# A change to a kernel

A Trainium2 kernel in raw Bass. Each change is traced through the code before it is run; then its result is given, and at the end why.

## The inputs

The reference program's inputs, by name, type and shape:

~~~text
x: float32 [128, 64, 128]
ctx_1024: float32 [128, 64, 128]
mask_BxSxS2_ik1: int32 [128, 64, 64]
L0_attn_Wqkv_w: float32 [384, 128]
L0_attn_Wqkv_b: float32 [384]
L0_attn_out_w: float32 [128, 128]
L0_attn_out_b: float32 [128]
L0_attn_distance_decay: float32 [1]
L0_xattn_Wq: float32 [128, 128]
L0_xattn_bq: float32 [128]
L0_xattn_Wk: float32 [32, 128]
L0_xattn_bk: float32 [32]
L0_xattn_Wv: float32 [32, 128]
L0_xattn_bv: float32 [32]
L0_xattn_Wo: float32 [128, 128]
L0_xattn_bo: float32 [128]
L0_xattn_ln_g: float32 [128]
L0_xattn_ln_b: float32 [128]
L0_ffn_router_w: float32 [8, 128]
L0_ffn_router_b: float32 [8]
L0_ffn_W: float32 [8, 128, 256]
L0_ffn_V: float32 [8, 128, 256]
L0_ffn_W_out: float32 [8, 256, 128]
L1_attn_Wq: float32 [128, 1024]
L1_attn_Wk: float32 [128, 1024]
L1_attn_Wv: float32 [128, 1024]
L1_attn_Wo: float32 [1024, 128]
L1_attn_bo: float32 [128]
L1_xattn_w_cq: float32 [128]
L1_xattn_b_cq: float32 []
L1_xattn_w_c: float32 [128]
L1_xattn_b_c: float32 []
L1_xattn_w_q: float32 [128]
L1_xattn_b_q: float32 []
L1_xattn_W_l: float32 [128, 512]
L1_xattn_b_l: float32 [128]
L1_ffn_wr: float32 [128, 8]
L1_ffn_br: float32 [8]
L1_ffn_w1: float32 [8, 128, 512]
L1_ffn_b1: float32 [8, 512]
L1_ffn_w2: float32 [8, 512, 128]
L1_ffn_b2: float32 [8, 128]
~~~

## The kernel

This version passes the check below. Parts that the changes do not touch are left out, as marked.

~~~python
from contextlib import ExitStack, contextmanager
import numpy as np
import concourse.bass as bass
from concourse import mybir
F32 = mybir.dt.float32
BF16 = mybir.dt.bfloat16
I32 = mybir.dt.int32
U32 = mybir.dt.uint32
ALU = mybir.AluOpType
ACT = mybir.ActivationFunctionType
AX = mybir.AxisListType
P = 128
SEQ = 64
LN_EPS = 1e-5
RSQRT_BITS = float(0x5F3759DF)
NEG = -1e30
H0, D0 = 16, 8
GRP = 4
# ... lines 19 to 21 left out
PAIRS = 8
UNROLL = 4
GROUP = 4
PEEL = 8
class Kept:
    def __init__(self, tiles):
        self.tiles = tiles
# ... lines 29 to 42 left out
def pipeline(eng, tiles, step, lag, unroll=UNROLL, peel=PEEL):
    body = (tiles - peel) // unroll
    for i in range(peel):
        step(i, i % unroll)
    with eng.Fori(0, body) as j:
        for u in range(unroll):
            step(j * unroll + (peel + u), u)
    for i in range(peel + body * unroll, tiles + lag):
        step(i, i % unroll)
def late(t, n):
    return not isinstance(t, int) or t >= n
def has(t, tiles):
    return not isinstance(t, int) or 0 <= t < tiles
def bc(ap, axis, n):
    return ap.unsqueeze(axis).to_broadcast([*ap.shape[:axis], n, *ap.shape[axis:]])
def keep_with_stats(dve, row, kept, st, mv, kept_mv, t, st_ready, mv_ready, mv_kept):
    dve.bn_stats(st, row).then_inc(st_ready, 1)
    dve.wait_ge(st_ready, t + 1)
    dve.tensor_scalar(kept, row, 1.0, None, ALU.mult)
    dve.bn_aggr(mv, st).then_inc(mv_ready, 1)
    dve.wait_ge(mv_ready, t + 1)
    dve.tensor_scalar(kept_mv, mv, 1.0, None, ALU.mult).then_inc(mv_kept, 1)
# ... lines 65 to 68 left out
class LoadedStats:
    def __init__(self, dve, k, st, sems, half, loaded):
        self.dve, self.k, self.st, self.loaded = dve, k, st, loaded
        self.st_ready, self.mv_ready, self.newton = sems
        self.count = k.tiles // GROUP // 2
        self.first = half * self.count
    def step(self, n):
        dve, k = self.dve, self.k
        if n < self.count:
# ... lines 78 to 82 left out
            op.then_inc(self.st_ready, 1)
        if n:
            dve.wait_ge(self.st_ready, n)
            for m in range(GROUP):
                op = dve.bn_aggr(k.mean_var[:, (self.first + n - 1) * GROUP + m], self.st[:, (n - 1) % 2, m])
            op.then_inc(self.mv_ready, 1)
        if n == self.count:
            tiles = slice(self.first * GROUP, (self.first + self.count) * GROUP)
            dve.wait_ge(self.mv_ready, self.count)
# ... lines 92 to 98 left out
class GroupStats:
    def __init__(self, dve, tiles, row, all_stats, st, mv, st_ready, mv_ready, mv_kept):
        self.dve, self.groups, self.row, self.all_stats, self.st, self.mv = dve, tiles // GROUP, row, all_stats, st, mv
        self.st_ready, self.mv_ready, self.mv_kept = st_ready, mv_ready, mv_kept
    def by_row(self, g, v):
        for n in range(GROUP):
            op = self.dve.bn_stats(self.st[:, v, n], self.row[:, v, n])
        op.then_inc(self.st_ready, 1)
    def keep_and_aggregate(self, made, v):
        kept = made - 1
        if has(made, self.groups):
            self.dve.wait_ge(self.st_ready, made + 1)
            if late(made, 2):
                self.dve.wait_ge(self.mv_kept, made - 1)
        if has(kept, self.groups):
            self.dve.wait_ge(self.mv_ready, kept + 1)
            self.dve.tensor_scalar(self.all_stats[:, group(kept)], self.mv[:, 1 - v], 1.0, None, ALU.mult)\
                .then_inc(self.mv_kept, 1)
        if has(made, self.groups):
            for n in range(GROUP):
                op = self.dve.bn_aggr(self.mv[:, v, n], self.st[:, v, n])
            op.then_inc(self.mv_ready, 1)
def layer_norm_scales(dve, k, mean_var, scale, shift, newton):
    tiles = mean_var.shape[1]
    ve, square = k.ln_var[:, 0:tiles], k.ln_square[:, 0:tiles]
    count = [0]
    def op(instruction):
        count[0] += 1
        instruction.then_inc(newton, 1)
        dve.wait_ge(newton, count[0])
    op(dve.tensor_scalar(ve, mean_var[:, :, 1], LN_EPS, None, ALU.add))
    op(dve.tensor_scalar(scale.bitcast(I32), ve.bitcast(I32), -0.5, RSQRT_BITS, ALU.mult, ALU.add))
    for _ in range(3):
        op(dve.tensor_tensor(square, scale, scale, ALU.mult))
# ... lines 133 to 140 stand in the diff
    with ExitStack() as c:
        def sb(n, shape, dt=F32):
            return c.enter_context(nc.sbuf_tensor(f"{name}_{n}", shape, dt))
        def ps(n, shape):
            return c.enter_context(nc.psum_tensor(f"{name}_{n}", shape, F32))
        new_sem = c.enter_context(stage_semaphores(nc))
        def sem(n):
# ... lines 148 to 158 stand in the diff
        rec = sb("rec", [P, 2, H0])
        o_sb = sb("o", [P, 2, H0, D0])
# ... lines 161 to 207 stand in the diff
        def _(sp):
            if not cross:
                sp.dma_start(k.mask_in[:], k.in_mask.rearrange("n p s -> p n s")).then_inc(mask_loaded, 16)
                issue_loads(sp, k.later_loads, later_loaded)
                sp.wait_ge(later_loaded, 16 * len(k.later_loads))
# ... lines 213 to 219 stand in the diff
        def _(pool):
            pool.memset(vbd[:], 0.0).then_inc(setup, 1)
            pool.wait_ge(setup, 1)
            pool.memset(vbd[0:SEQ, :, :, :, 0, D0:D0 + 1], 1.0)
# ... lines 224 to 302 stand in the diff
                                       start=True, stop=True)
                mm.then_inc(o_made, 1)
            def o_transpose(t, v):
                pe.wait_ge(o_ready, t + 1)
                if late(t, 1):
                    pe.wait_ge(x_added, t)
                pe.transpose(ot_ps, o_sb[:, v % 2].rearrange("p h d -> p (h d)"), k.ident[:]).then_inc(ot_made, 1)
            def out_project(t, v):
# ... lines 311 to 422 stand in the diff
        def sb(n, shape, dt=F32):
            return c.enter_context(nc.sbuf_tensor(f"xp_{n}", shape, dt))
        new_sem = c.enter_context(stage_semaphores(nc))
        def sem(n):
            return new_sem(f"xp_{n}")
        ROWS = [P, 2, GROUP, P]
        on, ot, xb, row = sb("on", ROWS), sb("ot", ROWS), sb("xb", ROWS), sb("row", ROWS)
        st = sb("st", [P, 2, GROUP, 6])
        mv = sb("mv", [P, 2, GROUP, 2])
# ... lines 432 to 434 left out
        on_ready, ot_made, ot_ready, y_made = sem("on_ready"), sem("ot_made"), sem("ot_ready"), sem("y_made")
        newton = sem("newton")
        xb_ready, x_added, row_kept = sem("xb_ready"), sem("x_added"), sem("row_kept")
        stored = [sem(f"stored{n}") for n in range(2)]
        st_ready, mv_ready, mv_kept = sem("st_ready"), sem("mv_ready"), sem("mv_kept")
# ... lines 440 to 442 left out
        def _(pool):
            pool.memset(zero_row[:], 0.0).then_inc(zeroed, 1)
            def step(g, u):
                if late(g, 2):
                    pool.wait_ge(x_added, g - 1)
                pool.tensor_tensor(xb[:, u], k.x_res[:, group(g)], bc(k.x_bo[:], 1, GROUP), ALU.add).then_inc(xb_ready, 1)
            group_pipeline(pool, NT, step, 0)
        @block.tensor
        def _(pe):
            def step(i, u):
                if has(i, NT // GROUP):
                    pe.wait_ge(on_ready, i + 1)
                    if late(i, 2):
                        pe.wait_ge(ot_ready, i - 1)
                    for n in range(GROUP):
                        mm = pe.transpose(ps_t[u][:, n], on[:, u, n], k.ident[:])
                    mm.then_inc(ot_made, 1)
                g, v = i - 1, 1 - u
                if has(g, NT // GROUP):
                    pe.wait_ge(ot_ready, g + 1)
                    if late(g, 2):
                        pe.wait_ge(x_added, g - 1)
                    for n in range(GROUP):
                        mm = pe.matmul(ps_y[v][:, n], ot[:, v, n], k.x_wo[:], start=True, stop=True)
                    mm.then_inc(y_made, 1)
            group_pipeline(pe, NT, step, 1)
        @block.scalar
        def _(act):
            def step(i, u):
                if has(i, NT // GROUP):
                    act.wait_ge(ot_made, i + 1)
# ... lines 474 to 521 left out
def set_up(nc, k):
    NT = k.tiles
    with ExitStack() as c:
        new_sem = c.enter_context(stage_semaphores(nc))
        def sem(n):
            return new_sem(f"su_{n}")
# ... lines 528 to 531 left out
        st = c.enter_context(nc.sbuf_tensor("su_st", [P, 2, GROUP, 6], F32))
        loaded, dd_loaded = sem("loaded"), sem("dd_loaded")
        newton = sem("newton")
        dd_ready, dec, st_ready, mv_ready = sem("dd_ready"), sem("dec"), sem("st_ready"), sem("mv_ready")
# ... lines 536 to 559 left out
def router(nc, k, name, weight, bias, xn_dram, x_copy_dram):
    NT = k.tiles
    NG = NT // GROUP
    with ExitStack() as c:
        def sb(n, shape, dt=F32):
            return c.enter_context(nc.sbuf_tensor(f"{name}_{n}", shape, dt))
        new_sem = c.enter_context(stage_semaphores(nc))
        def sem(n):
            return new_sem(f"{name}_{n}")
        BUFS = 4
        xn = sb("xn", [P, BUFS, GROUP, P])
        xt = sb("xt", [P, BUFS, GROUP, P])
# ... lines 572 to 575 left out
        xn_ready, xt_made, xt_ready = sem("xn_ready"), sem("xt_made"), sem("xt_ready")
# ... lines 577 to 650 left out
def chosen_slots(nc, k, name, top, slots, w_slot):
    NT = k.tiles
    NS = slots
    with ExitStack() as c:
        def sb(n, shape, dt=F32):
            return c.enter_context(nc.sbuf_tensor(f"{name}_{n}", shape, dt))
        new_sem = c.enter_context(stage_semaphores(nc))
        def sem(n):
            return new_sem(f"{name}_{n}")
# ... lines 660 to 662 left out
        first = sb("first", [P, NT])
# ... lines 664 to 674 left out
        part = sb("part", [P, 2, top, NT])
        zeros = sb("zeros", [P, NT])
# ... lines 677 to 695 left out
        done = sem("done")
# ... lines 697 to 731 left out
            def op(instruction):
                count[0] += 1
                instruction.then_inc(done, 1)
                dve.wait_ge(done, count[0])
# ... lines 736 to 823 left out
    NT = k.tiles
    with ExitStack() as c:
        def sb(n, shape, dt=F32):
            return c.enter_context(nc.sbuf_tensor(f"m0_{n}", shape, dt))
        new_sem = c.enter_context(stage_semaphores(nc))
        def sem(n):
            return new_sem(f"m0_{n}")
# ... lines 831 to 836 left out
        st = sb("st", [P, 2, GROUP, 6])
# ... lines 838 to 841 left out
        xt_made, xt_ready, h_made, gate_ready = sem("xt_made"), sem("xt_ready"), sem("h_made"), sem("gate_ready")
        hid_ready, y_made, y_ready = sem("hid_ready"), sem("y_made"), sem("y_ready")
        newton = sem("newton")
        st_ready, mv_ready = sem("st_ready"), sem("mv_ready")
# ... lines 846 to 938 left out
def wide_head_attention(nc, k):
    NT = k.tiles
    HALF = D1 // 2
    scale = float(D1) ** -0.5
    with ExitStack() as c:
        def sb(n, shape, dt=F32):
            return c.enter_context(nc.sbuf_tensor(f"wa_{n}", shape, dt))
        def ps(n, shape):
            return c.enter_context(nc.psum_tensor(f"wa_{n}", shape, F32))
        new_sem = c.enter_context(stage_semaphores(nc))
        def sem(n):
            return new_sem(f"wa_{n}")
        xn = sb("xn", [P, 2, P])
        xt = sb("xt", [P, 2, P])
        rot = [sb(f"rot{n}", [P, H1, 2, HALF]) for n in range(2)]
        cross = [sb(f"cross{n}", [P, H1, 2, HALF]) for n in range(2)]
        qt = sb("qt", [P, 2, PAIRS, P])
        kbd = sb("kbd", [P, 2, PAIRS, 2, P])
        vbd = sb("vbd", [P, 4, 2, PAIRS, 2, D1])
        sd = sb("sd", [P, 4, H1, SEQ])
        mx = sb("mx", [P, 4, H1])
        total = sb("total", [P, 2, H1])
        rec = sb("rec", [P, 2, H1])
        pt = sb("pt", [P, 2, PAIRS, P])
        o_sb = sb("o", [P, 2, H1, D1])
        ot = sb("ot", [P, 2, PAIRS, P])
        xb = sb("xb", [P, 2, P])
        row = sb("row", [P, 2, P])
        st = sb("st", [P, 2, 6])
        rest_st = sb("rest_st", [P, 2, GROUP, 6])
        mv = sb("mv", [P, 2, 2])
        ps_p = ps("ps_p", [P, 2, 512])
        ps_t = ps("ps_t", [P, PAIRS, P])
        ps_s = ps("ps_s", [P, H1, SEQ])
        ps_o = ps("ps_o", [P, 2, 512])
        newton = sem("newton")
        rest_sums, rest_ready, rest_newton = sem("rest_sums"), sem("rest_ready"), sem("rest_newton")
        setup = sem("setup")
        xn_ready, xt_made, xt_ready = sem("xn_ready"), sem("xt_made"), sem("xt_ready")
        qk_made = [sem("q_made"), sem("k_made")]
# ... lines 979 to 982 left out
        v_made, v_ready = sem("v_made"), sem("v_ready")
        s_made, mx_ready, s_taken, p_ready = sem("s_made"), sem("mx_ready"), sem("s_taken"), sem("p_ready")
        sub_ready = sem("sub_ready")
        total_ready, rec_ready = sem("total_ready"), sem("rec_ready")
        pt_made, pt_ready = sem("pt_made"), sem("pt_ready")
        o_made, o_ready, ot_made, ot_ready = sem("o_made"), sem("o_ready"), sem("ot_made"), sem("ot_ready")
        y_made, xb_ready, x_added = sem("y_made"), sem("xb_ready"), sem("x_added")
        st_ready, mv_ready, mv_kept = sem("st_ready"), sem("mv_ready"), sem("mv_kept")
        TURNS = [("o", 4, ot_ready), ("q", 1, qk_t_ready[0]), ("p", 3, pt_ready),
# ... lines 992 to 1008 left out
                def stage(t, v):
                    pool.wait_ge(crossed[n], t + 1)
                    pool.tensor_tensor(rot[n][:], rot[n][:], cross[n][:], ALU.add).then_inc(rotated[n], 1)
# ... lines 1012 to 1031 left out
                def stage(i, t, v):
                    if n == 0:
                        pe.wait_ge(xt_ready, t + 1)
                        if late(t, 1):
                            pe.wait_ge(v_ready, t)
                    else:
                        pe.wait_ge(crossed[0], t + 1)
                    weight = (k.l1_wq, k.l1_wk)[n]
                    for half in range(2):
                        mm = pe.matmul(ps_p[:, half], xt[:, v % 2], weight[:, half * 512:(half + 1) * 512],
                                       start=True, stop=True)
                    mm.then_inc(qk_made[n], 1)
# ... lines 1044 to 1052 left out
                def stage(i, t, v):
                    pe.wait_ge(rotated[n], t + 1)
                    wait_for_turn(pe, "qk"[n], i)
                    flat = rot[n][:].rearrange("p (n h) s d -> p n (h s d)", h=2)
                    for m in range(PAIRS):
                        mm = pe.transpose(ps_t[:, m], flat[:, m], k.ident[:])
                    mm.then_inc(qk_t_made[n], 1)
# ... lines 1060 to 1157 left out
            def normalise(t, v):
                if late(t, 2):
                    dve.wait_ge(xt_made, t - 1)
                dve.tensor_scalar(xn[:, v % 2], k.x_res[:, t], k.ln_scale[:, bass.ds(t, 1)], k.ln_shift[:, bass.ds(t, 1)],
                                  ALU.mult, ALU.add).then_inc(xn_ready, 1)
            def rotate(n):
                def stage(t, v):
                    dve.wait_ge(qk_made[n], t + 1)
                    if late(t, 1):
                        dve.wait_ge(qk_t_made[n], t)
                    src = ps_p[:].rearrange("p b (h s d) -> p (b h) s d", s=2, d=HALF)
                    dve.tensor_tensor(rot[n][:].rearrange("p h s d -> p (h s) d"), src.rearrange("p h s d -> p (h s) d"),
                                      bc(k.cos[:], 1, 2 * H1), ALU.mult)
                    dve.tensor_tensor(cross[n][:, :, 0], src[:, :, 1], bc(k.neg_sin[:], 1, H1), ALU.mult)
                    dve.tensor_tensor(cross[n][:, :, 1], src[:, :, 0], bc(k.sin[:], 1, H1), ALU.mult)\
                        .then_inc(crossed[n], 1)
# ... lines 1174 to 1219 left out
def context_scores(nc, k):
    NT = k.tiles
    NG = NT // GROUP
    with ExitStack() as c:
        def sb(n, shape, dt=F32):
            return c.enter_context(nc.sbuf_tensor(f"cs_{n}", shape, dt))
        new_sem = c.enter_context(stage_semaphores(nc))
        def sem(n):
            return new_sem(f"cs_{n}")
        ROWS = [P, 2, GROUP, P]
        xn, prod, att, e = sb("xn", ROWS), sb("prod", ROWS), sb("att", ROWS), sb("e", ROWS)
        cs = sb("cs", ROWS)
        ctx_t = sb("ctx_t", ROWS)
        COLUMN = [P, 2, GROUP]
        own = sb("own", COLUMN)
        neg_mx, total, rec = sb("neg_mx", COLUMN), sb("total", COLUMN), sb("rec", COLUMN)
        ps_x = [c.enter_context(nc.psum_tensor(f"cs_x{n}", [P, GROUP, P], F32)) for n in range(2)]
        ps_s = [c.enter_context(nc.psum_tensor(f"cs_s{n}", [P, GROUP, P], F32)) for n in range(2)]
        ps_a = [c.enter_context(nc.psum_tensor(f"cs_a{n}", [P, GROUP, P], F32)) for n in range(2)]
        ctx_loaded = [sem(f"ctx_loaded{n}") for n in range(2)]
        xn_ready, prod_ready, own_ready, xt_made = sem("xn_ready"), sem("prod_ready"), sem("own_ready"), sem("xt_made")
        cs_ready, s_made, mx_ready, e_ready = sem("cs_ready"), sem("s_made"), sem("mx_ready"), sem("e_ready")
        rec_ready, att_ready, at_made, at_ready = sem("rec_ready"), sem("att_ready"), sem("at_made"), sem("at_ready")
# ... lines 1243 to 1352 left out
def token_weights(nc, k):
    NT = k.tiles
    with ExitStack() as c:
        def sb(n, shape):
            return c.enter_context(nc.sbuf_tensor(f"tw_{n}", shape, F32))
        new_sem = c.enter_context(stage_semaphores(nc))
        def sem(n):
            return new_sem(f"tw_{n}")
        e = sb("e", [NT, 2, SEQ])
        mx = sb("mx", [NT, 2])
        rec = sb("rec", [NT, 2])
        ps_m = c.enter_context(nc.psum_tensor("tw_m", [P, 512], F32))
        ps_w = c.enter_context(nc.psum_tensor("tw_w", [P, 512], F32))
        m_made, sub_ready, e_ready, w_ready, w_made, op_done = (sem(n) for n in ("m_made", "sub_ready", "e_ready", "w_ready",
                                                                              "w_made", "op_done"))
# ... lines 1368 to 1393 left out
def context_mix(nc, k):
    NT = k.tiles
    NG = NT // GROUP
    with ExitStack() as c:
        def sb(n, shape, dt=F32):
            return c.enter_context(nc.sbuf_tensor(f"cm_{n}", shape, dt))
        new_sem = c.enter_context(stage_semaphores(nc))
        def sem(n):
            return new_sem(f"cm_{n}")
        ROWS = [P, 2, GROUP, P]
        ctx, xn, xb, row = sb("ctx", ROWS), sb("xn", ROWS), sb("xb", ROWS), sb("row", ROWS)
        wb = sb("wb", ROWS)
        feat = sb("feat", [P, 2, 4, GROUP, P])
        st = sb("st", [P, 2, GROUP, 6])
        mv = sb("mv", [P, 2, GROUP, 2])
        ps_x, ps_c, ps_q, ps_z = ([c.enter_context(nc.psum_tensor(f"cm_{q}{n}", [P, GROUP, P], F32)) for n in range(2)]
                                  for q in "xcqz")
        ctx_loaded = [sem(f"ctx_loaded{n}") for n in range(2)]
        xn_ready, wb_ready, xt_made, c_ready = sem("xn_ready"), sem("wb_ready"), sem("xt_made"), sem("c_ready")
        c2q_made, c2q_ready, q2c_made = sem("c2q_made"), sem("c2q_ready"), sem("q2c_made")
        c_c2q_ready, c_q2c_ready, z_made = sem("c_c2q_ready"), sem("c_q2c_ready"), sem("z_made")
        newton = sem("newton")
        xb_ready, x_added, row_kept = sem("xb_ready"), sem("x_added"), sem("row_kept")
        st_ready, mv_ready, mv_kept = sem("st_ready"), sem("mv_ready"), sem("mv_kept")
# ... lines 1418 to 1522 left out
def one_expert_ffn(nc, k, out_rows):
    NT = k.tiles
    NS = NT + NE - 1
    FF = 4
    with ExitStack() as c:
        def sb(n, shape, dt=F32):
            return c.enter_context(nc.sbuf_tensor(f"m1_{n}", shape, dt))
        new_sem = c.enter_context(stage_semaphores(nc))
        def sem(n):
            return new_sem(f"m1_{n}")
# ... lines 1533 to 1538 left out
        xt = sb("xt", [P, 2, P])
        hid = sb("hid", [P, 2, FF, P])
        xb = sb("xb", [P, 4, P])
# ... lines 1542 to 1550 left out
        from_ready, wt_ready, xt_made, xt_ready = (sem(n) for n in ("from_ready", "wt_ready", "xt_made", "xt_ready"))
        h_made, hid_ready, y_made, xb_ready, y_ready = (sem(n) for n in ("h_made", "hid_ready", "y_made", "xb_ready",
# ... lines 1553 to 1631 left out
        def _(dve):
            def step(i, u):
                t, v = i - 2, (u - 2) % 4
                if has(t, NS):
                    if late(t, 4):
                        dve.wait_ge(y_ready, t - 3)
                        dve.wait_ge(hid_ready, t - 3)
                        dve.wait_ge(y_made, t - 3)
# ... lines 1640 to 1643 left out
                    dve.tensor_tensor(xb[:, v], xg[:, v, 0:P], b2[:, v], ALU.add).then_inc(xb_ready, 1)
                t, v = i - 4, u
                if has(t, NS):
                    dve.wait_ge(xb_ready, t + 1)
                    if late(t, 4):
                        dve.wait_ge(scattered[v], 4 * (t - v))
                    dve.wait_ge(y_made, t + 1)
                    dve.tensor_scalar(to_row[:, v], k.scatter_idx[:, bass.ds(t, 1)], 1.0, None, ALU.mult)
                    dve.tensor_tensor(y[:, v], ps_y[v % 2][:, 0:P], xb[:, v], ALU.add).then_inc(y_ready, 1)
            pipeline(dve, NS, step, 4)
def issue_loads(queue, loads, loaded):
    for tile, src in loads:
        queue.dma_start(tile, src).then_inc(loaded, 16)
def build(nc, a):
    NT = a["x"].shape[0]
    k = Kept(NT)
    with ExitStack() as outer:
# ... lines 1661 to 1667 left out
        def res(n, shape, dt=F32, src=None, stack=outer, loads=None):
# ... lines 1669 to 1672 left out
        def rows(n):
# ... lines 1674 to 1682 left out
        def first(n, shape, dt=F32, src=None):
            return res(n, shape, dt, src, outer, k.first_loads)
        def later(n, shape, dt=F32, src=None):
            return res(n, shape, dt, src, outer, k.later_loads)
        k.x_res = first("x_res", [P, NT, P])
        k.mean_var = first("mean_var", [P, NT, 2])
        k.ln_scale = first("ln_scale", [P, NT])
# ... lines 1690 to 1695 stand in the diff
        slots = NT + NE - 1
        k.logits = later("logits", [P, NT, NE])
        k.iota_e = later("iota_e", [P, NE], src=a["iota"][:, 0:NE].to_broadcast([P, NE]))
        k.iota_cap = later("iota_cap", [P, NE], src=a["iota_cap"].to_broadcast([P, NE]))
# ... lines 1700 to 1703 left out
        k.before = later("before", [P, P], BF16, src=a["before"])
# ... lines 1705 to 1725 left out
        for n, part in enumerate(("l1_b_cq", "l1_b_c", "l1_b_q")):
# ... lines 1727 to 1731 left out
        with ExitStack() as moe0:
# ... lines 1733 to 1735 left out
            k.f0_v = m0("f0_v", [P, NE, 2 * P], src=a["f0_v"])
            k.f0_out = m0("f0_out", [P, NE, 2, P], src=a["f0_out"])
            k.w_slot = m0("w_slot", [P, NE * CAP // P])
            with ExitStack() as layer0:
# ... lines 1740 to 1748 stand in the diff
                k.x_bo = r0("x_bo_rows", [P, P], src=rows("x_bo"))
                k.x_bv_rows = r0("x_bv_rows", [P, P], src=rows("x_bv"))
                k.decay = r0("decay", [P, SEQ])
                k.mask_all = r0("mask_all", [P, NT, SEQ], BF16)
# ... lines 1753 to 1784 left out
def _layout(v):
    c, f, bf = np.ascontiguousarray, np.float32, mybir.dt.np(BF16)
    B = v["x"].shape[0]
    NT = B * SEQ // P
    i, s = np.arange(P), np.arange(SEQ)
    same = (i // SEQ)[:, None] == (i // SEQ)[None]
    o = {}
    o["dist"] = np.abs((i % SEQ)[:, None] - s[None]).astype(f)
    o["ident"] = np.eye(P, dtype=f)
# ... lines 1794 to 1800 stand in the diff
    o["empty_id"] = (P + NT * P + i[:, None] + P * np.arange(NT + NE)[None]).astype(f)
    o["before"] = (i[:, None] < i[None]).astype(bf)
    o["ones_bf"] = np.ones((P, P), bf)
    o["same_seq"] = same.astype(f)
# ... lines 1805 to 1817 left out
    o["a_wo"], o["a_bo"] = v["L0_attn_out_w"].T, v["L0_attn_out_b"].reshape(1, P)
    def repeated(w):
        return np.repeat(w.reshape(H0 // GRP, 1, D0, -1), GRP, axis=1).reshape(P, -1)
    o["x_wq"], o["x_bq"] = v["L0_xattn_Wq"].T, v["L0_xattn_bq"].reshape(P, 1)
# ... lines 1822 to 1827 stand in the diff
    o["f0_out"] = v["L0_ffn_W_out"].reshape(NE, 2, P, P).transpose(2, 0, 1, 3)
    halves = np.concatenate([np.arange(0, D1, 2), np.arange(1, D1, 2)])
    for q in "qk":
        o["l1_w" + q] = v["L1_attn_W" + q].reshape(P, H1, D1)[:, :, halves].reshape(P, H1 * D1)
# ... lines 1832 to 1858 left out
    NT = a["x"].shape[0]
# ... lines 1860 to 1866 left out
~~~

## The check

Each version is built for the chip and then run in the instruction-level simulator with its race detector on. The run must end, and the outputs must be finite and agree with the reference within bounds. A version can fail by a data race, a semaphore race, a deadlock, NaN or inf, wrong values, a read of memory that it has not written, or a refusal by the build. The simulator fills memory that was never written with NaN and refuses most reads of bytes that still belong to an earlier tile.

## Change 1, to the kernel above

~~~diff
--- before.py
+++ after.py
@@ -133,8 +133,25 @@
         op(dve.scalar_tensor_tensor(out=square, in0=square, scalar=-0.5, in1=ve, op0=ALU.mult, op1=ALU.mult))
         op(dve.scalar_tensor_tensor(out=scale, in0=square, scalar=1.5, in1=scale, op0=ALU.add, op1=ALU.mult))
     op(dve.scalar_tensor_tensor(out=shift, in0=mean_var[:, :, 0], scalar=-1.0, in1=scale, op0=ALU.mult, op1=ALU.mult))
+def scales_from_halves(dve, k, halves, mean_var, scale, shift, done, newton):
+    tiles = halves.shape[1]
+    part = k.ln_part[:, :, 0:tiles]
+    count = [0]
+    def op(instruction):
+        count[0] += 1
+        instruction.then_inc(done, 1)
+        dve.wait_ge(done, count[0])
+    op(dve.tensor_tensor(part[:, 0], halves[:, :, 1], halves[:, :, 4], ALU.subtract))
+    op(dve.tensor_tensor(part[:, 1], halves[:, :, 1], halves[:, :, 4], ALU.add))
+    op(dve.tensor_tensor(part[:, 2], halves[:, :, 2], halves[:, :, 5], ALU.add))
+    op(dve.scalar_tensor_tensor(out=part[:, 3], in0=part[:, 0], scalar=0.25, in1=part[:, 0], op0=ALU.mult, op1=ALU.mult))
+    op(dve.scalar_tensor_tensor(out=mean_var[:, :, 1], in0=part[:, 2], scalar=1.0 / P, in1=part[:, 3],
+                                op0=ALU.mult, op1=ALU.add))
+    op(dve.tensor_scalar(mean_var[:, :, 0], part[:, 1], 0.5, None, ALU.mult))
+    layer_norm_scales(dve, k, mean_var, scale, shift, newton)
 def small_head_attention(nc, k, name, cross):
     NT = k.tiles
+    SLOTS = 8
     scale = float(1.0 / np.sqrt(D0))
     wq, wk, wv, bq, bk, bv = ((k.x_wq, k.x_wk, k.x_wv, k.x_bq, k.x_bk, k.x_bv_rows) if cross else
                               (k.a_wq, k.a_wk, k.a_wv, k.a_bq, k.a_bk, k.a_bv))
@@ -148,11 +165,10 @@
             return new_sem(f"{name}_{n}")
         xn = sb("xn", [P, 2, P])
         xt = sb("xt", [P, 2, P])
-        q_sb = sb("q", [P, 2, P])
         k_sb = sb("k", [P, 2, P])
-        qm = sb("qm", [P, 2, GRP, P])
+        qm = sb("qm", [P, 2, 2, P])
         km = sb("km", [P, 2, GRP, P])
-        vbd = sb("vbd", [P, 4, 2, PAIRS, 2, D0 + 1])
+        vbd = sb("vbd", [P, SLOTS, 2, PAIRS, 2, D0 + 1])
         sd = sb("sd", [P, 4, H0, SEQ])
         mx = sb("mx", [P, 4, H0])
         pt = sb("pt", [P, 2, PAIRS, P])
@@ -161,47 +177,32 @@
         ctx_t = sb("ctx_t", [P, 4, P]) if cross else None
         ot_sb = sb("ot", [P, 2, P])
         xb = sb("xb", [P, 2, P])
-        row = sb("row", [P, 2, P])
-        st = sb("st", [P, 2, 6])
+        halves = sb("halves", [P, NT, 6])
         rest_st = sb("rest_st", [P, 2, GROUP, 6])
-        mv = sb("mv", [P, 2, 2])
-        ps_xt = ps("ps_xt", [P, 512])
-        ps_qkv = ps("ps_qkv", [P, 4, P])
+        ps_xq = ps("ps_xq", [P, 4, P])
+        ps_kv = ps("ps_kv", [P, 4, P])
         ps_s = ps("ps_s", [P, H0, SEQ])
         ps_pt = ps("ps_pt", [P, PAIRS, P])
         ps_o = ps("ps_o", [P, 512])
         ps_y = ps("ps_y", [P, 512])
         o_ps = ps_o[:, 0:H0 * (D0 + 1)].rearrange("p (h d) -> p h d", d=D0 + 1)
         ot_ps, y_ps = ps_y[:, 0:P], ps_y[:, P:2 * P]
-        newton = sem("newton")
+        newton, from_halves = sem("newton"), sem("from_halves")
         rest_sums, rest_ready, rest_newton = sem("rest_sums"), sem("rest_ready"), sem("rest_newton")
         setup = sem("setup")
         mask_loaded, later_loaded = sem("mask_loaded"), sem("later_loaded")
         ctx_loaded = [sem(f"ctx_loaded{n}") for n in range(4)]
-        xn_ready = sem("xn_ready")
-        xt_made = sem("xt_made")
-        xt_ready = sem("xt_ready")
-        qkv_made = sem("qkv_made")
-        qkv_ready = sem("qkv_ready")
-        masked = sem("masked")
-        s_made = sem("s_made")
-        s_taken = sem("s_taken")
-        mx_ready = sem("mx_ready")
-        sub_ready = sem("sub_ready")
-        p_ready = sem("p_ready")
-        pt_made = sem("pt_made")
-        pt_ready = sem("pt_ready")
-        o_made = sem("o_made")
-        rec_ready = sem("rec_ready")
-        o_ready = sem("o_ready")
-        ot_made = sem("ot_made")
-        ot_ready = sem("ot_ready")
-        y_made = sem("y_made")
-        xb_ready = sem("xb_ready")
-        x_added = sem("x_added")
-        st_ready = sem("st_ready")
-        mv_ready = sem("mv_ready")
-        mv_kept = sem("mv_kept")
+        xn_ready, xt_made, xt_ready = sem("xn_ready"), sem("xt_made"), sem("xt_ready")
+        q_made, q_ready = sem("q_made"), sem("q_ready")
+        kv_made, k_ready, v_ready, km_ready = sem("kv_made"), sem("k_ready"), sem("v_ready"), sem("km_ready")
+        s_made, s_taken, mx_ready = sem("s_made"), sem("s_taken"), sem("mx_ready")
+        scores_begun = sem("scores_begun")
+        sub_ready, p_ready = sem("sub_ready"), sem("p_ready")
+        pt_made, pt_ready = sem("pt_made"), sem("pt_ready")
+        o_made, rec_ready, o_ready = sem("o_made"), sem("rec_ready"), sem("o_ready")
+        ot_made, ot_ready, y_made = sem("ot_made"), sem("ot_ready"), sem("y_made")
+        xb_ready, x_added, o_kept, summed = sem("xb_ready"), sem("x_added"), sem("o_kept"), sem("summed")
+        LAST = 11
         nc.scalar.preload_act_table(ACT.Exp)
         block = c.enter_context(nc.Block())
         @block.sync
@@ -213,7 +214,7 @@
                 return
             def load_ctx(t, u):
                 if late(t, 4):
-                    sp.wait_ge(qkv_made, t - 3)
+                    sp.wait_ge(kv_made, t - 3)
                 sp.dma_start(ctx_t[:, u, :], k.in_ctx_t[t]).then_inc(ctx_loaded[u], 16)
             pipeline(sp, NT, load_ctx, 0)
         @block.gpsimd
@@ -224,79 +225,78 @@
             pool.memset(vbd[SEQ:P, :, :, :, 1, D0:D0 + 1], 1.0).then_inc(setup, 1)
             def subtract_max(t, v):
                 pool.wait_ge(mx_ready, t + 1)
-                pool.tensor_tensor(sd[:, v], sd[:, v], mx[:, v].unsqueeze(2).to_broadcast([P, H0, SEQ]),
+                pool.tensor_tensor(sd[:, v % 4], sd[:, v % 4], mx[:, v % 4].unsqueeze(2).to_broadcast([P, H0, SEQ]),
                                    ALU.subtract).then_inc(sub_ready, 1)
             def split_heads(t, v):
-                pool.wait_ge(qkv_ready, t + 1)
+                pool.wait_ge(k_ready, t + 1)
                 if late(t, 2):
                     pool.wait_ge(s_made, t - 1)
                 pool.tensor_tensor(km[:, v % 2], bc(k_sb[:, v % 2], 1, GRP), k.head_mask[:].to_broadcast([P, GRP, P]),
-                                   ALU.mult)
-                pool.tensor_tensor(qm[:, v % 2], bc(q_sb[:, v % 2], 1, GRP), k.group_mask[:].to_broadcast([P, GRP, P]),
-                                   ALU.mult).then_inc(masked, 1)
+                                   ALU.mult).then_inc(km_ready, 1)
             def add_bias(t, v):
                 if cross:
                     pool.wait_ge(o_ready, t + 1)
-                    if late(t, 2):
-                        pool.wait_ge(mv_kept, t - 1)
-                    pool.tensor_tensor(row[:, v % 2], o_sb[:, v % 2].rearrange("p h d -> p (h d)"), bv[:],
-                                       ALU.add).then_inc(xb_ready, 1)
+                    pool.tensor_tensor(k.o_all[:, t], o_sb[:, v % 2].rearrange("p h d -> p (h d)"), bv[:],
+                                       ALU.add).then_inc(o_kept, 1)
                 else:
                     if late(t, 2):
                         pool.wait_ge(x_added, t - 1)
                     pool.tensor_tensor(xb[:, v % 2], k.x_res[:, t], k.a_bo[:], ALU.add).then_inc(xb_ready, 1)
             def step(i, u):
-                for stage, behind in ((subtract_max, 4), (split_heads, 2), (add_bias, 6)):
+                for stage, behind in ((subtract_max, 5), (split_heads, 3), (add_bias, 9)):
                     if has(i - behind, NT):
-                        stage(i - behind, (u - behind) % UNROLL)
-            pipeline(pool, NT, step, 6, UNROLL, 3 * UNROLL)
+                        stage(i - behind, (u - behind) % SLOTS)
+            pipeline(pool, NT, step, LAST, SLOTS, 2 * SLOTS)
         @block.tensor
         def _(pe):
             pe.wait_ge(setup, 2)
             def x_transpose(t, v):
                 pe.wait_ge(xn_ready, t + 1)
                 if late(t, 1):
-                    pe.wait_ge(xt_ready, t)
-                pe.transpose(ps_xt[:, 0:P], xn[:, v % 2], k.ident[:]).then_inc(xt_made, 1)
+                    pe.wait_ge(q_ready, t)
+                pe.transpose(ps_xq[:, 0], xn[:, v % 2], k.ident[:]).then_inc(xt_made, 1)
             def project(t, v):
                 pe.wait_ge(xt_ready, t + 1)
+                pe.matmul(ps_xq[:, 1], wq[:], xt[:, v % 2], start=True, stop=True).then_inc(q_made, 1)
                 if late(t, 1):
-                    pe.wait_ge(qkv_ready, t)
+                    pe.wait_ge(v_ready, t)
                 if cross:
-                    pe.wait_ge(ctx_loaded[v], 16 + 4 * (t - v))
-                kv = ctx_t[:, v] if cross else xt[:, v % 2]
-                pe.matmul(ps_qkv[:, 0], wq[:], xt[:, v % 2], start=True, stop=True)
-                pe.matmul(ps_qkv[:, 1], wk[:], kv, start=True, stop=True)
+                    pe.wait_ge(ctx_loaded[v % 4], 16 + 4 * (t - v % 4))
+                kv = ctx_t[:, v % 4] if cross else xt[:, v % 2]
+                pe.matmul(ps_kv[:, 0], wk[:], kv, start=True, stop=True)
                 for b in range(2):
                     for half in range(2):
-                        mm = pe.matmul(ps_qkv[half * SEQ:(half + 1) * SEQ, 2 + b], kv[:, b * SEQ:(b + 1) * SEQ],
-                                       wv[:], start=True, stop=True)
-                mm.then_inc(qkv_made, 1)
+                        mm = pe.matmul(ps_kv[half * SEQ:(half + 1) * SEQ, 1 + b], kv[:, b * SEQ:(b + 1) * SEQ],
+                                       wv[:, half], start=True, stop=True)
+                mm.then_inc(kv_made, 1)
             def scores(t, v):
-                pe.wait_ge(masked, t + 1)
+                pe.wait_ge(q_ready, t + 1)
+                pe.wait_ge(km_ready, t + 1)
                 if late(t, 1):
                     pe.wait_ge(s_taken, t)
-                for g in range(GRP):
-                    for b in range(2):
-                        rows = slice(b * SEQ, (b + 1) * SEQ)
-                        mm = pe.matmul(ps_s[rows, GRP * g:GRP * g + GRP], qm[:, v % 2, g, rows],
-                                       km[:, v % 2, :, rows], start=True, stop=True)
+                pe.sem_inc(scores_begun, 1)
+                for odd in range(2):
+                    for pair in range(2):
+                        g, of = 2 * pair + odd, slice(pair * SEQ, (pair + 1) * SEQ)
+                        for b in range(2):
+                            rows = slice(b * SEQ, (b + 1) * SEQ)
+                            mm = pe.matmul(ps_s[rows, GRP * g:GRP * g + GRP], qm[of, v % 2, odd, rows],
+                                           km[of, v % 2, :, rows], start=True, stop=True)
                 mm.then_inc(s_made, 1)
             def p_transpose(t, v):
                 pe.wait_ge(p_ready, t + 1)
                 if late(t, 1):
-                    pe.wait_ge(pt_ready, 2 * t)
-                flat = sd[:, v].rearrange("p (n h) s -> p n (h s)", h=2)
+                    pe.wait_ge(pt_ready, t)
+                flat = sd[:, v % 4].rearrange("p (n h) s -> p n (h s)", h=2)
                 for n in range(PAIRS):
                     mm = pe.transpose(ps_pt[:, n], flat[:, n], k.ident[:])
                 mm.then_inc(pt_made, 1)
             def values(t, v):
-                pe.wait_ge(pt_ready, 2 * t + 1)
+                pe.wait_ge(pt_ready, t + 1)
+                pe.wait_ge(v_ready, t + 1)
                 if late(t, 1):
                     pe.wait_ge(o_ready, t)
                 for n in range(PAIRS):
-                    if n == PAIRS // 2:
-                        pe.wait_ge(pt_ready, 2 * t + 2)
                     for b in range(2):
                         rows = slice(b * SEQ, (b + 1) * SEQ)
                         mm = pe.matmul(o_ps[rows, 2 * n:2 * n + 2], pt[:, v % 2, n, rows], vbd[:, v, b, n],
@@ -311,112 +311,117 @@
                 pe.wait_ge(ot_ready, t + 1)
                 pe.matmul(y_ps, ot_sb[:, v % 2], k.a_wo[:], start=True, stop=True).then_inc(y_made, 1)
             def step(i, u):
-                for stage, behind in ((x_transpose, 1), (o_transpose, 7), (p_transpose, 6), (project, 2),
-                                      (out_project, 7), (values, 6), (scores, 3)):
+                for stage, behind in ((project, 2), (scores, 4), (out_project, 10), (p_transpose, 7), (o_transpose, 9),
+                                      (x_transpose, 1), (values, 8)):
                     if cross and stage in (o_transpose, out_project):
                         continue
                     if has(i - behind, NT):
-                        stage(i - behind, (u - behind) % UNROLL)
-            pipeline(pe, NT, step, 7, UNROLL, 3 * UNROLL)
+                        stage(i - behind, (u - behind) % SLOTS)
+            pipeline(pe, NT, step, LAST, SLOTS, 2 * SLOTS)
         @block.scalar
         def _(act):
             act.wait_ge(setup, 2)
+            def normalise(t, v):
+                if late(t, 2):
+                    act.wait_ge(xt_made, t - 1)
+                act.activation(xn[:, v % 2], k.x_res[:, t], ACT.Identity, scale=k.ln_scale[:, bass.ds(t, 1)],
+                               bias=k.ln_shift[:, bass.ds(t, 1)]).then_inc(xn_ready, 1)
             def x_copy(t, v):
                 act.wait_ge(xt_made, t + 1)
                 if late(t, 2):
-                    act.wait_ge(qkv_made, t - 1)
-                act.copy(xt[:, v % 2], ps_xt[:, 0:P]).then_inc(xt_ready, 1)
-            def qkv_copy(t, v):
-                act.wait_ge(qkv_made, t + 1)
+                    act.wait_ge(kv_made, t - 1)
+                act.copy(xt[:, v % 2], ps_xq[:, 0]).then_inc(xt_ready, 1)
+            def kv_copy(t, v):
+                act.wait_ge(kv_made, t + 1)
                 if late(t, 2):
-                    act.wait_ge(masked, t - 1)
-                act.activation(k_sb[:, v % 2], ps_qkv[:, 1], ACT.Identity, bias=bk[:])
-                act.activation(q_sb[:, v % 2], ps_qkv[:, 0], ACT.Identity, bias=bq[:])
-                if late(t, 4):
-                    act.wait_ge(o_made, t - 3)
-                for half in range(2):
-                    rows = slice(half * SEQ, (half + 1) * SEQ)
-                    src = ps_qkv[rows, 2:4].rearrange("p b (n h d) -> p b n h d", h=2, d=D0)
-                    op = act.copy(vbd[rows, v, :, :, half, 0:D0], src[:, :, :, half])
-                op.then_inc(qkv_ready, 1)
+                    act.wait_ge(km_ready, t - 1)
+                act.activation(k_sb[:, v % 2], ps_kv[:, 0], ACT.Identity, bias=bk[:]).then_inc(k_ready, 1)
+                if late(t, SLOTS):
+                    act.wait_ge(o_made, t - SLOTS + 1)
+                act.copy(vbd[:, v, :, :, :, 0:D0], ps_kv[:, 1:3].rearrange("p b (n h d) -> p b n h d", h=2, d=D0))\
+                   .then_inc(v_ready, 1)
             def exponential(t, v):
                 act.wait_ge(sub_ready, t + 1)
-                act.activation(sd[:, v], sd[:, v], ACT.Exp, scale=scale).then_inc(p_ready, 1)
+                act.activation(sd[:, v % 4], sd[:, v % 4], ACT.Exp, scale=scale).then_inc(p_ready, 1)
             def p_copy(t, v):
                 act.wait_ge(pt_made, t + 1)
                 if late(t, 2):
                     act.wait_ge(o_made, t - 1)
-                for half in range(2):
-                    pairs = slice(half * PAIRS // 2, (half + 1) * PAIRS // 2)
-                    act.copy(pt[:, v % 2, pairs], ps_pt[:, pairs]).then_inc(pt_ready, 1)
+                act.copy(pt[:, v % 2], ps_pt[:]).then_inc(pt_ready, 1)
             def o_copy(t, v):
                 act.wait_ge(ot_made, t + 1)
                 if late(t, 2):
                     act.wait_ge(y_made, t - 1)
                 act.activation(ot_sb[:, v % 2], ot_ps, ACT.Identity, bias=bv[:]).then_inc(ot_ready, 1)
             def step(i, u):
-                for stage, behind in ((x_copy, 1), (o_copy, 7), (p_copy, 6), (qkv_copy, 2), (exponential, 4)):
+                for stage, behind in ((kv_copy, 2), (exponential, 6), (p_copy, 7), (o_copy, 9), (x_copy, 1),
+                                      (normalise, 0)):
                     if cross and stage is o_copy:
                         continue
                     if has(i - behind, NT):
-                        stage(i - behind, (u - behind) % UNROLL)
-            pipeline(act, NT, step, 7, UNROLL, 3 * UNROLL)
+                        stage(i - behind, (u - behind) % SLOTS)
+                if not cross and isinstance(i, int) and i == 12:
+                    act.wait_ge(rest_newton, 12)
+            pipeline(act, NT, step, LAST, SLOTS, 2 * SLOTS)
         @block.vector
         def _(dve):
             norm = ((k.o_mean_var, k.o_scale[:], k.o_shift[:]) if cross else
                     (k.mean_var, k.ln_scale[:], k.ln_shift[:]))
-            def normalise(t, v):
-                if late(t, 2):
-                    dve.wait_ge(xt_made, t - 1)
-                dve.tensor_scalar(xn[:, v % 2], k.x_res[:, t], k.ln_scale[:, bass.ds(t, 1)], k.ln_shift[:, bass.ds(t, 1)],
-                                  ALU.mult, ALU.add).then_inc(xn_ready, 1)
             def softmax(t, v):
                 dve.wait_ge(s_made, t + 1)
                 if late(t, 4):
                     dve.wait_ge(pt_made, t - 3)
                 if cross:
-                    dve.scalar_tensor_tensor(out=sd[:, v], in0=bc(k.mask_all[:, t], 1, H0), scalar=NEG, in1=ps_s[:],
+                    dve.scalar_tensor_tensor(out=sd[:, v % 4], in0=bc(k.mask_all[:, t], 1, H0), scalar=NEG, in1=ps_s[:],
                                              op0=ALU.mult, op1=ALU.add).then_inc(s_taken, 1)
                 else:
-                    dve.tensor_tensor(sd[:, v], ps_s[:], bc(k.decay[:], 1, H0), ALU.mult).then_inc(s_taken, 1)
+                    dve.tensor_tensor(sd[:, v % 4], ps_s[:], bc(k.decay[:], 1, H0), ALU.mult).then_inc(s_taken, 1)
                 dve.wait_ge(s_taken, t + 1)
-                dve.tensor_reduce(mx[:, v], sd[:, v], AX.X, ALU.max).then_inc(mx_ready, 1)
+                dve.tensor_reduce(mx[:, v % 4], sd[:, v % 4], AX.X, ALU.max).then_inc(mx_ready, 1)
+            def split_groups(t, v):
+                dve.wait_ge(q_made, t + 1)
+                if late(t, 2):
+                    dve.wait_ge(s_made, t - 1)
+                dve.scalar_tensor_tensor(out=qm[:, v % 2], in0=bc(ps_xq[:, 1], 1, 2), scalar=bq[:],
+                                         in1=k.pair_mask[:].to_broadcast([P, 2, P]), op0=ALU.add, op1=ALU.mult)\
+                   .then_inc(q_ready, 1)
             def divide(t, v):
                 dve.wait_ge(o_made, t + 1)
+                dve.reciprocal(rec[:, v % 2], o_ps[:, :, D0]).then_inc(rec_ready, 1)
                 if late(t, 2):
-                    dve.wait_ge(xb_ready if cross else ot_made, t - 1)
-                dve.reciprocal(rec[:, v % 2], o_ps[:, :, D0]).then_inc(rec_ready, 1)
+                    dve.wait_ge(o_kept if cross else ot_made, t - 1)
                 dve.wait_ge(rec_ready, t + 1)
                 dve.tensor_tensor(o_sb[:, v % 2], o_ps[:, :, 0:D0], rec[:, v % 2].unsqueeze(2).to_broadcast([P, H0, D0]),
                                   ALU.mult).then_inc(o_ready, 1)
             def residual(t, v):
-                all_rows, all_stats = (k.o_all, k.o_mean_var) if cross else (k.x_res, k.mean_var)
-                dve.wait_ge(xb_ready, t + 1)
-                if late(t, 2):
-                    dve.wait_ge(mv_kept, t - 1)
+                if cross:
+                    dve.wait_ge(o_kept, t + 1)
+                else:
+                    dve.wait_ge(xb_ready, t + 1)
+                    dve.wait_ge(y_made, t + 1)
+                    dve.tensor_tensor(k.x_res[:, t], y_ps, xb[:, v % 2], ALU.add).then_inc(x_added, 1)
+            def sums(t, v):
                 if not cross:
-                    dve.wait_ge(y_made, t + 1)
-                    dve.tensor_tensor(row[:, v % 2], y_ps, xb[:, v % 2], ALU.add).then_inc(x_added, 1)
                     dve.wait_ge(x_added, t + 1)
-                keep_with_stats(dve, row[:, v % 2], all_rows[:, t], st[:, v % 2], mv[:, v % 2], all_stats[:, t], t,
-                                st_ready, mv_ready, mv_kept)
+                dve.bn_stats(halves[:, t], (k.o_all if cross else k.x_res)[:, t]).then_inc(summed, 1)
             def make_mask(t, v):
-                if not late(t, 1):
+                if not late(t, 4):
                     dve.wait_ge(mask_loaded, 16)
-                dve.scalar_tensor_tensor(out=k.mask_all[:, t], in0=k.mask_in[:, t], scalar=0.0, in1=k.future[:],
-                                         op0=ALU.is_equal, op1=ALU.max)
+                dve.scalar_tensor_tensor(out=k.mask_all[:, bass.ds(t - 3, 4)], in0=k.mask_in[:, bass.ds(t - 3, 4)],
+                                         scalar=0.0, in1=bc(k.future[:], 1, 4), op0=ALU.is_equal, op1=ALU.max)
             rest = LoadedStats(dve, k, rest_st, (rest_sums, rest_ready, rest_newton), 1, 16)
             def step(i, u):
-                for stage, behind in ((softmax, 4), (residual, 7), (divide, 6), (normalise, 0), (make_mask, 7)):
-                    if cross and stage is make_mask:
-                        continue
+                for stage, behind in ((softmax, 4), (residual, LAST - 1), (split_groups, 2), (sums, LAST - 1),
+                                      (divide, 8)):
                     if has(i - behind, NT):
-                        stage(i - behind, (u - behind) % UNROLL)
+                        stage(i - behind, (u - behind) % SLOTS)
+                if not cross and u % 4 == 3 and has(i, NT):
+                    make_mask(i, u)
                 if not cross and isinstance(i, int) and 3 <= i <= 3 + rest.count:
                     rest.step(i - 3)
-            pipeline(dve, NT, step, 7, UNROLL, 3 * UNROLL)
-            dve.wait_ge(mv_kept, NT)
-            layer_norm_scales(dve, k, *norm, newton)
+            pipeline(dve, NT, step, LAST, SLOTS, 2 * SLOTS)
+            dve.wait_ge(summed, NT)
+            scales_from_halves(dve, k, halves[:], *norm, from_halves, newton)
 def project_cross(nc, k):
     NT = k.tiles
     with ExitStack() as c:
@@ -1690,6 +1695,7 @@
         k.ln_shift = first("ln_shift", [P, NT])
         k.ln_var = first("ln_var", [P, NT])
         k.ln_square = first("ln_square", [P, NT])
+        k.ln_part = first("ln_part", [P, 4, NT])
         k.ident = first("ident", [P, P], src=a["ident"])
         k.neg_ident = first("neg_ident", [P, P], BF16, src=a["neg_ident"])
         k.future = first("future", [P, SEQ], BF16, src=a["future"])
@@ -1740,9 +1746,10 @@
                 def r0(n, shape, dt=F32, src=None):
                     return res(n, shape, dt, src, layer0, k.first_loads)
                 k.head_mask = r0("head_mask", [P, GRP, 1], src=a["head_mask"])
-                k.group_mask = r0("group_mask", [P, GRP, 1], src=a["group_mask"])
-                k.a_wq, k.a_wk, k.a_wv, k.a_wo, k.x_wq, k.x_wk, k.x_wv, k.x_wo = (
-                    r0(n, [P, P], src=a[n]) for n in ("a_wq", "a_wk", "a_wv", "a_wo", "x_wq", "x_wk", "x_wv", "x_wo"))
+                k.pair_mask = r0("pair_mask", [P, 2, 1], src=a["pair_mask"])
+                k.a_wq, k.a_wk, k.a_wo, k.x_wq, k.x_wk, k.x_wo = (
+                    r0(n, [P, P], src=a[n]) for n in ("a_wq", "a_wk", "a_wo", "x_wq", "x_wk", "x_wo"))
+                k.a_wv, k.x_wv = (r0(n, [P, 2, P], src=a[n]) for n in ("a_wv", "x_wv"))
                 k.a_bq, k.a_bk, k.a_bv, k.x_bq, k.x_bk, k.x_ln_g, k.x_ln_b = (
                     r0(n, [P, 1], src=a[n]) for n in ("a_bq", "a_bk", "a_bv", "x_bq", "x_bk", "x_ln_g", "x_ln_b"))
                 k.a_bo = r0("a_bo_rows", [P, P], src=rows("a_bo"))
@@ -1794,7 +1801,7 @@
     o["neg_ident"] = (NEG * np.eye(P)).astype(bf)
     o["future"] = (s[None] > (i % SEQ)[:, None]).astype(bf)
     o["head_mask"] = ((i // D0) % GRP == np.arange(GRP)[:, None]).T.astype(f)[:, :, None]
-    o["group_mask"] = (i // (GRP * D0) == np.arange(GRP)[:, None]).T.astype(f)[:, :, None]
+    o["pair_mask"] = ((i // (GRP * D0)) % 2 == np.arange(2)[:, None]).T.astype(f)[:, :, None]
     o["iota"] = np.arange(256, dtype=f).reshape(1, 256)
     o["iota_cap"] = (CAP * np.arange(NE) + 1).astype(f).reshape(1, NE)
     o["place"] = i.astype(f).reshape(P, 1)
@@ -1822,6 +1829,11 @@
     o["x_wk"], o["x_bk"] = repeated(v["L0_xattn_Wk"]).T, repeated(v["L0_xattn_bk"])
     o["x_wv"], o["x_bv"] = repeated(v["L0_xattn_Wv"]).T, repeated(v["L0_xattn_bv"]).reshape(1, P)
     o["x_wo"], o["x_bo"] = v["L0_xattn_Wo"].T, v["L0_xattn_bo"].reshape(1, P)
+    for n in ("a_wv", "x_wv"):
+        by_half = np.zeros((P, 2, H0 // 2, 2, D0), f)
+        for half in range(2):
+            by_half[:, half, :, half] = o[n].reshape(P, H0 // 2, 2, D0)[:, :, half]
+        o[n] = by_half.reshape(P, 2, P)
     o["x_ln_g"], o["x_ln_b"] = v["L0_xattn_ln_g"].reshape(P, 1), v["L0_xattn_ln_b"].reshape(P, 1)
     o["f0_rw"], o["f0_rb"] = v["L0_ffn_router_w"].T, v["L0_ffn_router_b"].reshape(1, NE)
     o["f0_w"], o["f0_v"] = v["L0_ffn_W"].transpose(1, 0, 2), v["L0_ffn_V"].transpose(1, 0, 2)
~~~

### Trace

1. The diff, in order.
   - `scales_from_halves` is new: it reads `halves`, writes `k.ln_part` and `mean_var`, and counts on `from_halves`.
   - `SLOTS = 8`; `q_sb`, `row`, `st`, `mv` go; `qm` shrinks to `[P,2,2,P]`; `vbd` gets 8 slots; `halves` is added.
   - PSUM: `ps_xt`/`ps_qkv` become `ps_xq`/`ps_kv`.
   - Semaphores are split: `q_*`, `kv_made`, `k_ready`, `v_ready`, `km_ready`, `scores_begun`, `o_kept`, `summed`.
   - SP waits on `kv_made`. Pool makes only `km` and writes `k.o_all` when cross.
   - PE: K=64 scores, `wv[:, half]`, new stage order.
   - ACT: takes `normalise`, copies all of `vbd`, one `p_copy`, a `rest_newton` wait.
   - DVE: `split_groups`, `sums`, a residual straight into `x_res`, masks four tiles at a time.
   - `build`/`_layout`: `ln_part`, `pair_mask`, `[P,2,P]` value weights.

2. Statistics. With `bn_stats` giving count, mean and count times variance for each half, the mean is (m1+m4)/2 and the variance (s2+s5)/128 + 0.25(m1-m4)². The code forms 0.25·part0·part0 and `1.0 / P` times part2: equal. Each op waits on its own increment. `dve.wait_ge(summed, NT)` stands before the first read of `halves`. The Trainium skill does not say the field order, but the formula is consistent with it.

3. PSUM space: `ps_xq` 1 bank, `ps_kv` 1, `ps_s` 16·64·4 = 4096 B = 2, `ps_pt` 2, `ps_o` 1, `ps_y` 1, which makes 8. SBUF: `vbd` gains 4·1152 = 4608 B, less 2048 for `qm` and 1024 each for `q_sb` and `row`; small growth, total not printed.

4. Does bank `ps_xq` meet two engines? Transpose(t) waits `q_ready >= t`, so DVE has read q of t-1. Matmul q(t) waits `xt_ready >= t+1`, so ACT has read column 0. DVE reads after `q_made`, and the next PE write to the bank is transpose(t+1), behind `q_ready >= t+1`. Every pair is ordered. `ps_kv`: ACT reads K then V, and the next K matmul waits `v_ready >= t`; ACT is FIFO, so the K read is over too.

5. Scores. Group g = 2·pair+odd covers heads 4g to 4g+3. Eight heads fill 2048 B, so the bank is g//2 = pair. Row tile 0 (pair 0) writes bank 0 and row tile 64 (pair 1) writes bank 1. PSUM in the Trainium skill names two row tiles in one bank × quadrant as a collision; here each bank sees one row tile. Values: partitions of half `pair` hold groups 2·pair and 2·pair+1; `pair_mask` keeps (i//32)%2 == odd. That is group g. `km` masks heads by (i//8)%4. Output 64 × (4·64), correct.

6. Values. `by_half[:, half, :, half]` leaves the other half's columns zero. The four matmuls write partitions half·64 and up, column 1+b, 128 wide. The one copy to `vbd[:, v, :, :, :, 0:D0]` puts zeros in off-diagonal blocks and leaves column D0 with the Pool's ones. Does the five-dimension operand fit? Source b, n, h, d strides 128, 16, 8, 1 merge fully; destination 144, 18, 9, 1 merges to [9,32],[1,8]. Even unmerged there are four free dims, which the ISA's 4-D layout in the SBUF page can hold.

7. Slot reuse. `vbd`: tile 8 waits `o_made >= 1`, so values(0) is done; tile 23 waits 16, which covers tile 15. `sd`, v%4: softmax(4) waits `pt_made >= 1`. `qm`: tile 2 waits `s_made >= 1`. `km` the same; `k_sb` waits `km_ready`; `xt` waits `kv_made`, the later of both readers; `pt` waits `o_made`; `o_sb` waits `ot_made` or `o_kept` before its write. `ctx_loaded[v % 4]` at t=13: v=5, slot 1, 16+4·12 = 64, the fourth load. Correct.

8. Deadlock, step i. PE project(i-2) needs `xt_ready` from ACT step i-1. scores(i-4) needs q from DVE step i-2 and km from Pool step i-1. o_transpose(i-9) needs `x_added` of i-10, from DVE step i, whose residual needs softmax(i-4) first; `s_made` and `y_made` come from scores and out_project, earlier in PE's step i. x_transpose(i-1) needs split_groups(i-2), DVE step i, which waits `s_made >= i-3` (tile i-4, already issued) and `q_made`. values(i-8) needs ACT and DVE step i-1. ACT's kv_copy, p_copy, o_copy and x_copy each wait on PE in the same step, in PE's order except kv first; none gates a PE item of the same step ahead of it. No cycle.

9. Does ACT read unscaled columns? Tiles 0 to 12 use first-half scales if NT/2 > 12; later ones follow `act.wait_ge(rest_newton, 12)`. `layer_norm_scales` has 2+9+1 = 12 ops. The call inside `LoadedStats` is left out. For an NT of 64, count is 8 and the last rest step is i=11, inside DVE's peel of 16. DVE step 11 needs at most ACT's steps up to 11, issued before the wait. It ends.

10. `x_res` written in place: residual(t) waits `xb_ready` (Pool's read) and `y_made`, which follows from `xn_ready` of t (ACT's read). `sums` waits `x_added`. Cross: `residual` waits `o_kept` ahead of `sums` on the same engine. The final writes of `ln_scale` follow all tiles' chains.

11. Masks: i=3 writes 0..3 after `mask_loaded`; i=19 (loop, u=3) writes 16..19; the last i=NT-1 when NT is a multiple of 4. No tile is missed.

12. Loop constants: first looped i is 16, so the smallest t is 6 (residual) and kv_copy has t=14 ≥ 8; `late` returning true is correct. The run ends at NT+10 and the last residual is at NT+9.

13. `scores_begun` is incremented by PE and no printed line waits on it; it orders nothing and can release nothing.

14. `ps_y`: out_project(t) follows `ot_ready`, and o_transpose(t+1) follows `x_added >= t+1`. Closed.

15. No fault follows from the printed lines. The riskiest new access is ACT's read of `ln_scale`, closed by `act.wait_ge(rest_newton, 12)`; next is the row-tiled scores, closed by one bank per `pair`. The forecast is a pass, with residual doubt over operand rules and unseen lines.

Verdict before the run: it passes the check (chance of passing: 77 in 100).

### Result

The version passed the check. It also gave the right result on a Trainium2 chip.

## Why change 1 passed

A near version deadlocked:

~~~text
DeadlockException: Deadlock detected!
simulate(): machine quiescent with 9 timeline(s) still parked — deadlock:
  Core 0: DVE waits for PL, PL waits for DVE.
  The program has branches, so an instruction said to be still to come may never run.
  Core 0: DVE is stuck at I-5376 (EventSemaphore, just before kernel.py:383): ca_o_kept (Sem230) is 0 and must be >= 1. PL I-3327 (TensorTensor, kernel.py:238) would add 1, but PL is stuck at it; 23 more instructions would add to it.
[cut]
~~~

From that version to this one:

~~~diff
--- before.py
+++ after.py
@@ -197,4 +197,5 @@
         kv_made, k_ready, v_ready, km_ready = sem("kv_made"), sem("k_ready"), sem("v_ready"), sem("km_ready")
         s_made, s_taken, mx_ready = sem("s_made"), sem("s_taken"), sem("mx_ready")
+        scores_begun = sem("scores_begun")
         sub_ready, p_ready = sem("sub_ready"), sem("p_ready")
         pt_made, pt_ready = sem("pt_made"), sem("pt_ready")
@@ -202,5 +203,5 @@
         ot_made, ot_ready, y_made = sem("ot_made"), sem("ot_ready"), sem("y_made")
         xb_ready, x_added, o_kept, summed = sem("xb_ready"), sem("x_added"), sem("o_kept"), sem("summed")
-        LAST = 9 if cross else 11
+        LAST = 11
         nc.scalar.preload_act_table(ACT.Exp)
         block = c.enter_context(nc.Block())
@@ -274,4 +275,5 @@
                 if late(t, 1):
                     pe.wait_ge(s_taken, t)
+                pe.sem_inc(scores_begun, 1)
                 for odd in range(2):
                     for pair in range(2):
~~~

The easiest place to break is the cross pass on DVE. One step lists `(softmax, 4), (residual, LAST - 1), (split_groups, 2), (sums, LAST - 1), (divide, 8)`, so `residual` is issued before `divide`. In cross mode `residual(t)` waits `o_kept >= t + 1`. Pool raises `o_kept` in `add_bias`, which first waits `o_ready >= t + 1`, and only DVE's `divide(t)` raises `o_ready`.

With `LAST = 11`, `residual` is 10 behind: tile 0 is divided in step 8, taken by Pool in step 9, and waited for in step 10. The `divide` that the wait depends on always lies two DVE steps earlier.

The near version had `LAST = 9 if cross else 11`. That puts `residual(0)` in step 8, in front of `divide(0)` on the same in-order queue. DVE waits for Pool, and Pool waits for a DVE instruction behind that wait. The message shows this: `ca_o_kept` is 0 and must be >= 1, and PL I-3327, the TensorTensor that would add 1, is itself stuck. The printed part does not name Pool's semaphore; by the code it is `o_ready`, the only wait in `add_bias` ahead of that instruction in cross mode. The `scores_begun` lines also differ, but no printed line waits on that semaphore. The deciding rule, a same-queue wait ahead of its own source, comes from the code and the message.

The trace in hindsight. The forecast was right. One detail is false: step 8 says that ACT's copies follow PE's order "except kv first", but `project` is also first in PE's step, so there is no exception; nothing rests on it. Step 8 asked the right question, but followed only the non-cross chain `x_added` from residual; the loop `o_kept`, `o_ready`, `divide` was never traced. Step 10 noted that cross `residual` waits `o_kept`, and step 12 that the last residual falls at NT+9; neither compared the distances 10 and 8. So "No cycle" was true but unproved for cross, and step 15 named other accesses as riskiest. Step 9 rested on the left-out call inside `LoadedStats` and an assumed NT of 64. Step 13 is borne out by the code: `scores_begun` releases nothing. The result settles the doubts about operand legality, space and field order, in the simulator and on the chip run.

To carry over. When a software pipeline's stage distances or order change, follow each wait, in each mode, through the other engine back to its source, and check that the source is issued on the waiting queue before the wait.
